# A change to a kernel

A Trainium2 kernel in raw Bass. Each change is traced through the code before it is run; then its result is given, and at the end why.

## The inputs

The reference program's inputs, by name, type and shape:

~~~text
L0_attn_x: float32 [2, 1024, 256]
L0_attn_slope_rate: float32 [16, 1, 1]
L0_attn_W_qkvu: float32 [1024, 256]
L0_attn_W_out: float32 [256, 256]
L0_ffn_wg: float32 [8, 256]
L0_ffn_sh_gate: float32 [512, 256]
L0_ffn_sh_up: float32 [512, 256]
L0_ffn_sh_down: float32 [256, 512]
L0_ffn_ex_gate: float32 [8, 512, 256]
L0_ffn_ex_up: float32 [8, 512, 256]
L0_ffn_ex_down: float32 [8, 256, 512]
L0_c: float32 [2, 256]
L0_wmod: float32 [256, 1536]
~~~

## The kernel

This version passes the check below. Parts that the changes do not touch are left out, as marked.

~~~python
import numpy as np
from contextlib import ExitStack
import concourse.bass as bass
from concourse import mybir
P = 128
B, S, D = 2, 1024, 256
KD = D // P
NH, DH = 16, 16
HP = P // DH
NT = B * S // P
NC = S // P
NE, FF, NSH = 8, 512, 8
KF = FF // P
TOP = 2
PIECE = KD * FF
NPIECE = 3
SLOT = 2 * NPIECE * PIECE
SECOND_DOWN = 3 * SLOT
HOMES = [x * SLOT + (2 * PIECE if x >= 3 else 0) for x in range(NE)]
FIRST_HOME = HOMES[-1] + SLOT
SHARED_AT = NE * SLOT + 4 * NH * P
NG = TOP * NT + NE - 1
ROW = 2 * D
LN_EPS, RMS_EPS = 1e-5, 1e-6
GT = 4
NA = 12
NF = NT + NG
N_IT = NT + 5
GN = GT * P
NV = 2 * (D + DH)
HALF = 2 * (3 * KD * GN) + 2 * GT * NV
RING = (5, 4, 7, 6)
NXG = 4
NXT = 3
PARTS_AT, SCALED_AT = (2, 9, 11, 13), (0, 1, 2, 3)
COPIES = NH + 7
PASSES = ((0, 0), (0, 1), (1, 0))
def build(nc, t):
    f32, bf16, i32, u32, u8 = mybir.dt.float32, mybir.dt.bfloat16, mybir.dt.int32, mybir.dt.uint32, mybir.dt.uint8
    ALU, ACT, AX = mybir.AluOpType, mybir.ActivationFunctionType, mybir.AxisListType
    ctx = ExitStack()
    with ctx:
        def sb(name, shape, dt=f32):
            return ctx.enter_context(nc.sbuf_tensor(name, shape, dt))
        def sem(name):
            return ctx.enter_context(nc.semaphore(name))
        wx = sb("wx", [P, SHARED_AT + SLOT], bf16)
        WX_AT = nc.lookup_mloc("wx").addr
        att = wx[:, 0:SHARED_AT].bitcast(f32)
        at = [0]
        def in_att(n):
            at[0] += n
            return att[:, at[0] - n:at[0]]
# ... lines 54 to 74 left out
        def keep(name):
            return kept[:, kept_at[name]:kept_at[name] + KEPT_PARTS[name]]
# ... lines 77 to 102 left out
        def carve(n, dt=f32):
            words = n if dt == f32 else n // 2
            used[0] += words
            return tmp[:, used[0] - words:used[0]] if dt == f32 else tmp[:, used[0] - words:used[0]].bitcast(dt)
        def two_t():
            return carve(2 * D).rearrange("p (a k n) -> p a k n", a=2, k=KD)
# ... lines 109 to 129 left out
        def at_tmp(word, n, dt=f32):
            return tmp[:, word:word + n] if dt == f32 else tmp[:, word:word + n].bitcast(dt)
        xT = [at_tmp(0, D, bf16), at_tmp(D, D, bf16), w_parts[:, KD * 4 * D - D:].bitcast(bf16)]
        sg = [at_tmp(516, FF), at_tmp(1540, FF)]
        hf = [at_tmp(1028, FF), at_tmp(5128, FF)]
        hs = [at_tmp(2052, FF, bf16), at_tmp(2564, FF, bf16)]
        xg = [at_tmp(w + i * (D + TOP), D + TOP, u32) for w in (3076, 4104) for i in range(2)]
        yb = [at_tmp(3592 + i * D, D) for i in range(2)]
        mark_low = [woutg[:].rearrange("p b k n -> p (b k n)").bitcast(bf16).rearrange("p (n m) -> p n m", n=NT),
                    w_parts[:, 0:NT * P // 2].bitcast(bf16).rearrange("p (n m) -> p n m", n=NT)]
# ... lines 140 to 144 left out
        def home(x, q):
            at_ = HOMES[x] + 2 * q * PIECE
            return wx[:, at_:at_ + 2 * PIECE].bitcast(f32)
# ... lines 148 to 151 left out
        def route(n, dt=f32):
            rused[0] += n
            a = rt[:, rused[0] - n:rused[0]]
            return a if dt == f32 else a.bitcast(dt)
        def route3(dt=f32):
            return route(NT * NE, dt).rearrange("p (t e) -> p t e", t=NT)
# ... lines 158 to 175 left out
        key, rank = route(NE), route(NE)
        ahead, turn_of = (route(NE * NE).rearrange("p (a b) -> p a b", a=NE) for _ in range(2))
        tiles_ahead = rest.rearrange("p t e -> p (t e)")[:, 0:NE * NE].rearrange("p (a b) -> p a b", a=NE)
        order_f = route(NE + 1)
        assert rused[0] <= KD * 4 * D - D
        order = sb("order", [1, NE + 1], i32)
        slot_of = sb("slot_of", [1, NG], i32)
        src_i = sb("src_i", [P, NG], u32)
        ustrict = sb("ustrict", [P, P], bf16)
        onesb = sb("onesb", [P, P], bf16)
        ps = ctx.enter_context(nc.psum_tensor("ps", [P, 8, 512], f32))
        def half(bank, at, n=P):
            return ps[:, bank, at:at + n]
        names = ("decay_tables_loaded lag_loaded ident_loaded u_weights_loaded decay_zeros decay_row_made decay_stored decay_loaded "
                 "idle_zeroed c_exp c_one c_inverse qkvu_loaded wout_loaded c_loaded tables_loaded wmod_cols_loaded wmod_rows_loaded "
                 "values_zeroed late_values_zeroed first_whole first_u_taken tables_made c_silu eps_set decays_made key_decay_made "
                 "woutg_made mod_cols mod_products mod_rows_taken mod_rows_stored mod_rows mod_sign mod_size mod_small "
                 "ln1_stats ln1_moments ln1_root ln1_inverse ln1_shift ln1_rows ln1_turned inputs_high part_low "
                 "projected u_taken v_taken qk_whole qk_high qkvu_high qkvu_low "
                 "q_masked q_summed q_decayed k_turned k_decayed scores weighted values_added "
                 "kv_product state_made state_masked state_decayed squares y_gated "
                 "out_product rms_root rms_inverse x1_made ln2_stats ln2_moments ln2_root ln2_inverse "
                 "ln2_shift ln2_rows h2_scaled h2_made h2_high h2_low h2_turned h2_taken logit_product "
                 "logits_taken counts_loaded expert_high expert_low "
                 "shared_loaded down_loaded shared_high shared_low routing routing_exp ranks rows_found "
                 "low_marked tile_marked marks_weighted gate_product "
                 "up_product gate_silu inner_made inner_high inner_low "
                 "weight_made down_product shared_taken result_made gate_difference gate_made x1_stored weights_stored rows_added "
                 "second_scaled shared_scaled x1_added base_stored last_taken last_loaded last_summed out_stored").split()
        s = {n: sem("s_" + n) for n in names}
        s_xg = [sem(f"s_xg{i}") for i in range(NXG)]
        s_turned = [sem(f"s_turned{i}") for i in range(NXT)]
        s_x = [sem(f"s_xin{g}") for g in range(NT // GT)]
        s_rows = [sem(f"s_rows{i}") for i in range(NT // 4)]
        s_ld = [sem(f"s_ld{q}") for q in range(NPIECE)]
        TURN_BANKS = ((0, 1), (2, 3))
        KT_BANK, OUT_BANK, O_BANK, H_BANK = 5, 4, 6, 7
        GATE_BANKS, UP_BANKS, DOWN_BANKS, FREE_BANK = (1, 3), (2, 5), (6, 4), 7
        block = ctx.enter_context(nc.Block())
        def wait(eng, name, value):
            if not isinstance(value, int) or value > 0:
                eng.wait_ge(s[name] if isinstance(name, str) else name, value)
        def token_group(i):
            return i // B + NT // GT // B * (i % B)
        def tile_of(n):
            c, b = n // B, n % B
            return c + NC * b, b, B * (c // GT) + b, c % GT
        def group_start(n):
            return (n // B) % GT == 0
        WHOLE = {}
        for kind, i in (("h", 0), ("h", 1), ("qk", 0), ("h", 2), ("qk", 1), ("h", 3), ("qk", 2), ("qk", 3)):
            for j in range(KD if kind == "h" else 2 * KD):
                WHOLE[kind, i, j] = len(WHOLE)
        def low_of(kind, i, j):
            return WHOLE[kind, i, j] + 1
        def zeros_beside(x, par):
            at_ = (DH, D)[par]
            return vz[x][:, :, at_:at_ + D].rearrange("p t (g z) -> p t g z", z=2 * DH)[:, :, :, 0:DH]
        def mine(n, last=NT):
            return 0 <= n < last
        NSTATE = NT - B
        def attention_over(e):
            e.wait_ge(s["logits_taken"], NT)
            e.wait_ge(s["h2_low"], NT)
            e.wait_ge(s["h2_high"], NT)
            e.wait_ge(s["h2_turned"], NT)
            e.wait_ge(s["x1_made"], NT)
        FIRST_RANK = 4
        def routed(f):
            return NA <= f < NA + NG
        def shared_of(f):
            return f if f < NA else f - NG
        def is_tile(f):
            return 0 <= f < NF
        def down_free(e, f):
            if routed(f - 2):
                wait(e, "result_made", f - 1 - NA)
            elif f - 2 < NA:
                wait(e, "shared_taken", f - 1)
            else:
                wait(e, "last_taken", shared_of(f - 2) + 1 - NA)
        def weights(part, low):
            return low * NPIECE * PIECE + part * PIECE
        def shared_part(whole_, at_):
            return whole_, wx[:, at_[0]:at_[0] + PIECE], wx[:, at_[1]:at_[1] + PIECE]
        def both_halves(c):
            return early_rows.rearrange("p (b c d) -> p b c d", b=B, d=D)[:, :, c:c + 2].rearrange("p b c d -> p b (c d)")
        SHARED_PARTS = [shared_part(both_halves(NC - 4), [SHARED_AT + weights(2, a) for a in range(2)]),
# ... lines 264 to 266 left out
        SHARED_PARTS_AT = PARTS_AT
        PIECES_AT = {NA - 4 + q: ((0, q),) for q in range(NPIECE)}
        PIECES_AT.update({NA - 1 + 4 * (x - 1) + q: ((x, q),) for x in range(1, NE) for q in range(NPIECE)})
        ROUTING_AT = {4: 13, 5: 2, 6: 6, 7: 7, 8: 5, 9: 5, 10: 4}
        EARLY_PICKS = 6
        RANK_AT, MARK_AT, FIND_AT, EXP_AT = 4, 6, 9, 5
        RT_PICKED, RT_BEHIND, RT_PLACED, RT_WEIGHTS, RT_ORDER, RT_COLUMNS, RT_SLOTS, RT_FLAGS = 23, 24, 36, 41, 47, 52, 57, 59
        @block.sync
        def _(e):
            xin = t["x"].rearrange("(t p) d -> p t d", p=P)
            def load_x(i):
                g = token_group(i)
                e.dma_start(xres[:, GT * g:GT * (g + 1), :], xin[:, GT * g:GT * (g + 1), :]).then_inc(s_x[i], 16)
# ... lines 280 to 320 left out
            def turn_rows(f):
                if routed(f):
                    j = f - NA
                    e.wait_ge(s_xg[j % NXG], 16 * (j // NXG + 1))
                    rows = xg[j % NXG][:, 0:D].bitcast(bf16)
                else:
                    g = shared_of(f)
                    e.wait_ge(s["h2_high"], g + 1)
                    e.wait_ge(s["h2_low"], g + 1)
                    rows = h2s[:, tile_of(g)[0]]
                wait(e, "up_product", f - NXT + 1)
                e.dma_start_transpose(xT[f % NXT].rearrange("p (m n) -> p m n", n=P), rows).then_inc(s_turned[f % NXT], 16)
            def load_expert(n, x):
                for q in range(NPIECE):
                    wait(e, s_ld[q], 16 * n)
                    e.dma_start(home(x, q), t["wexp"][x, :, q, :]).then_inc(s_ld[q], 16)
# ... lines 337 to 348 left out
                load_expert(x - 1, x)
                if x > 3:
                    turn_rows(x - 1)
            e.wait_ge(s["shared_low"], len(SHARED_PARTS))
            load_expert(NE - 1, 0)
            turn_rows(NE - 1)
            turn_rows(NE)
            out_of = t["out"][0:B * S, :].rearrange("(t p) d -> p t d", p=P)
            last_of = [slice(NA // B + NC * b, NC + NC * b) for b in range(B)]
            e.wait_ge(s["x1_made"], NT)
            for b in range(B):
                e.dma_start(out_of[:, last_of[b], :], xres[:, last_of[b], :]).then_inc(s["x1_stored"], 16)
            e.dma_start(t["out"][B * S:B * S + P, :], xres[:, 0, :]).then_inc(s["x1_stored"], 16)
            turn_rows(NE + 1)
            turn_rows(NE + 2)
            e.wait_ge(s["routing"], RT_WEIGHTS)
            e.dma_start(t["h2rows"][:, D:].rearrange("(t p) d -> p t d", p=P), w12.bitcast(u32)).then_inc(s["weights_stored"], 16)
            turn_rows(NE + 3)
            turned_behind = {NA - 6: (0,), NA - 5: (1,), NA - 4: (2, 3), NA - 3: (4,), NA - 1: (5,)}
            for g in range(NA):
                tile = tile_of(g)[0]
                e.wait_ge(s["x1_added"], g + 1)
                e.dma_start(out_of[:, tile, :], shared_out[:, tile]).then_inc(s["base_stored"], 16)
                for j in turned_behind.get(g, ()):
                    turn_rows(NA + j)
            for f in range(NA + 6, NF):
                turn_rows(f)
            e.wait_ge(s["rows_added"], 16 * NG)
            e.wait_ge(s["weight_made"], NG)
            e.wait_ge(s["result_made"], NG)
            for b in range(B):
                e.dma_start(last_sums[:, b::B], out_of[:, last_of[b], :]).then_inc(s["last_loaded"], 16)
            for i in range(NT - NA):
                e.wait_ge(s["last_summed"], i + 1)
                e.dma_start(out_of[:, tile_of(NA + i)[0], :], last_sums[:, i]).then_inc(s["out_stored"], 16)
            e.wait_ge(s["x1_stored"], 16 * (B + 1))
            e.wait_ge(s["base_stored"], 16 * NA)
            e.wait_ge(s["out_stored"], 16 * (NT - NA))
        @block.gpsimd
        def _(e):
            for par in range(2):
                e.memset(zeros_beside(0, par), 0.0).then_inc(s["values_zeroed"], 1)
            e.wait_ge(s["mod_rows"], 16)
            e.wait_ge(s["wout_loaded"], 16)
            e.wait_ge(s["scores"], 2)
            for b in range(B):
                e.tensor_tensor(woutg[:, b], wout, modr[:, b, 0:1, :].to_broadcast([P, KD, D]), ALU.mult).then_inc(s["woutg_made"], 1)
            def step_attention(n):
                h, w = n - 4, n - 1
                if mine(h):
                    p, b = h % 2, h % B
                    wait(e, "ln2_rows", h + 1)
                    e.tensor_tensor(xn2[:, p], xn2[:, p], modr[:, b, 2], ALU.mult).then_inc(s["h2_scaled"], 1)
                    wait(e, "h2_scaled", h + 1)
                    wait(e, "h2_turned", h - 1)
# ... lines 404 to 425 left out
                    e.tensor_tensor(h2s[:, tile, D:2 * D], h2[:, h % 2], h2s[:, tile, 0:D], ALU.subtract).then_inc(s["h2_low"], 1)
            def scale_down(b, part):
                if b == 1:
                    e.wait_ge(s["shared_scaled"], part + 1)
                elif part == 0:
                    e.wait_ge(s["down_loaded"], 16 * 2)
                else:
                    e.wait_ge(s["woutg_made"], B)
                e.tensor_tensor((first_down, raw_down)[b][part].rearrange("p (k n) -> p k n", n=D), raw_down[part].rearrange("p (k n) -> p k n", n=D),
                                modr[:, b, 3:4, :].to_broadcast([P, KF // 2, D]), ALU.mult).then_inc(s[("shared_scaled", "second_scaled")[b]], 1)
            for n in range(N_IT):
                step_attention(n)
                if n in SCALED_AT:
                    scale_down(SCALED_AT.index(n) // 2, SCALED_AT.index(n) % 2)
            e.wait_ge(s["second_scaled"], 2)
            e.tensor_tensor(modr[:, 1, 3], modr[:, 1, 3], modr[:, 0, 3], ALU.subtract).then_inc(s["gate_difference"], 1)
            def gather(j):
                if j < NXG + 2:
                    wait(e, "weight_made", j - NXG + 1)
                    if j >= NXG:
                        f = NA + j - NXG
                        e.wait_ge(s_turned[f % NXT], 16 * (f // NXT + 1))
                else:
                    e.wait_ge(s["result_made"], j - NXG - 1)
                e.indirect_dma_start(xg[j % NXG], None, t["h2rows"],
                                     bass.IndirectOffsetOnAxis(ap=src_i[:, j:j + 1], axis=0)).then_inc(s_xg[j % NXG], 16)
            def add_rows(j):
                wait(e, "rows_added", 16 * j)
                if j + NXG + 2 >= NG:
                    e.wait_ge(s["result_made"], j + 1)
                e.indirect_dma_start(t["out"], bass.IndirectOffsetOnAxis(ap=dst_i[:, j:j + 1], axis=0),
                                     yb[(NA + j) % 2], None, compute_op=ALU.add).then_inc(s["rows_added"], 16)
            def add_x1(g):
                tile = tile_of(g)[0]
                e.wait_ge(s["shared_taken"], g + 1)
                e.wait_ge(s["x1_made"], g + 1)
                e.tensor_tensor(shared_out[:, tile], shared_out[:, tile], xres[:, tile], ALU.add).then_inc(s["x1_added"], 1)
            for g in range(NA - 5):
                add_x1(g)
            e.wait_ge(s["rows_found"], 1)
            for i in range(NT // 4):
                e.wait_ge(s_rows[i], 64)
            e.wait_ge(s["weights_stored"], 16)
            gather(0)
            gather(1)
            add_x1(NA - 5)
            gather(2)
            gather(3)
            add_x1(NA - 4)
            add_x1(NA - 3)
            for j in range(NXG, NG + NXG):
                if j < NG:
                    gather(j)
                if j - NXG < 2:
                    add_x1(NA - 2 + j - NXG)
                if j == NXG + 2:
                    e.wait_ge(s["rows_found"], 2)
                    e.wait_ge(s["x1_stored"], 16 * (B + 1))
                    e.wait_ge(s["base_stored"], 16 * NA)
                if j >= NXG + 2:
# ... lines 486 to 489 left out
        def _(e):
# ... lines 491 to 500 left out
            def ln1_root(groups):
                for i in groups:
                    wait(e, "ln1_moments", GT * (i + 1))
                    e.activation(rs1[:, 0, GT * i:GT * (i + 1)], mv1[:, GT * i:GT * (i + 1), 1], ACT.Sqrt, bias=epst[:, 0:1]).then_inc(s["ln1_root"], 1)
            def weights_high(c):
                part = slice((3, 2, 0, 1)[c] * D, (3, 2, 0, 1)[c] * D + D)
                e.wait_ge(s["qkvu_loaded" if c else "u_weights_loaded"], 16)
                e.activation(w_hl[:, 0, :, part], wqkvu[:, :, part], ACT.Copy).then_inc(s["qkvu_high"], 1)
            def fill_whole(kind, i, j, src, func, **scaled):
                at_ = WHOLE[kind, i, j]
                wait(e, "part_low", at_ - 3)
                return e.activation(whole[:, at_ % 4], src, func, **scaled)
            def inputs(i):
                b = i % B
                e.wait_ge(s["ln1_turned"], GT * (i + 1))
                e.wait_ge(s["mod_cols"], 1)
                for k in range(KD):
                    src = ps[:, TURN_BANKS[i % 2][k], :]
                    scaled = dict(scale=modc[:, 1, k, b:b + 1], bias=modc[:, 0, k, b:b + 1])
                    fill_whole("h", i, k, src, ACT.Identity, **scaled).then_inc(s["inputs_high"], 1)
                    e.activation(h_hl[:, i, 0, k, :], src, ACT.Identity, **scaled).then_inc(s["inputs_high"], 1)
            def first_inputs():
                e.wait_ge(s["ln1_turned"], GT)
                e.wait_ge(s["mod_cols"], 1)
                for k in range(KD):
                    wait(e, "first_whole", k)
                    e.activation(h_hl[:, 0, 0, k, :], ps[:, TURN_BANKS[0][k], :], ACT.Identity, scale=modc[:, 1, k, 0:1],
                                 bias=modc[:, 0, k, 0:1]).then_inc(s["inputs_high"], 2)
            def take_first_u():
                for x in range(KD):
                    e.wait_ge(s["projected"], x + 1)
                    e.activation(ufeat[0][:, 0, x, :], ps[:, RING[x], :], ACT.Copy).then_inc(s["first_u_taken"], 1)
            def take_values(i):
                e.wait_ge(s[("values_zeroed", "late_values_zeroed")[i // 2]], 2)
                for x in range(2):
                    e.wait_ge(s["projected"], 8 * i + 2 + x + 1)
                    for y in range(2):
                        plain = vz[i // 2][:, GT * (i % 2) + 2 * x + y].rearrange("p (r z) -> p r z", r=2)[:, :, 0:D].rearrange(
                            "p r (g z) -> p g r z", g=8)[:, :, :, 0:DH]
                        e.activation(plain, half(RING[(8 * i + 2 + x) % 4], y * D, D).rearrange("p (g r z) -> p g r z", g=8, r=2),
                                     ACT.Copy).then_inc(s["v_taken"], 1)
            def queries_keys(i):
                for j in range(2 * KD):
                    e.wait_ge(s["projected"], 8 * i + 4 + j + 1)
                    src = ps[:, RING[(8 * i + 4 + j) % 4], :]
                    fill_whole("qk", i, j, src, ACT.Silu).then_inc(s["qk_whole"], 1)
                    dst = (q_hl, k_hl)[j // KD][i // 2][:, i % 2, 0, j % KD, :]
                    e.activation(dst, src, ACT.Silu).then_inc(s["qk_high"], 1)
            def mask_queries(n):
                _, b, i, j = tile_of(n)
                if group_start(n):
                    wait(e, "qk_high", 2 * KD * i + KD)
                    wait(e, "part_low", low_of("qk", i, KD - 1))
                if n == 0:
                    e.wait_ge(s["ln1_turned"], NT)
                wait(e, "scores", n - 1)
                for r in range(2):
                    e.activation(qz[:, n % 2, :, :, r, :], q_hl[i // 2][:, i % 2, :, :, j * P:(j + 1) * P], ACT.Copy,
                                 scale=parcol[:, r:r + 1]).then_inc(s["q_masked"], 1)
            def step_attention(n):
# ... lines 561 to 600 left out
                if n in SHARED_PARTS_AT:
# ... lines 602 to 604 left out
                    elif n == SHARED_PARTS_AT[1]:
                        e.wait_ge(s["second_scaled"], 2)
                        e.wait_ge(s["values_added"], NT // 2)
                        e.wait_ge(s["kv_product"], NT // 2)
                    else:
                        e.wait_ge(s["shared_loaded"], 16 * 2)
                    if n < SHARED_PARTS_AT[2]:
                        high, whole_ = (a_.rearrange("p (b n) -> p b n", b=B) if len(a_.shape) == 2 else a_ for a_ in (high, whole_))
                    e.activation(high, whole_, ACT.Copy).then_inc(s["shared_high"], 1)
                if mine(l):
# ... lines 615 to 619 left out
            def split_high(x, q):
                if q == 0:
                    if x == 0:
                        e.wait_ge(s["routing"], RT_ORDER)
                    loaded_at[x] = e.value_load(order[0:1, x + 1:x + 2], min_val=0, max_val=HOMES[-1])
                wait(e, "expert_low", NPIECE * x)
                e.wait_ge(s_ld[q], 16 * NE)
                to = loaded_at[x - 1] if x else FIRST_HOME
                e.activation(wx[:, bass.ds(to + weights(q, 0), PIECE)] if x else wx[:, to + weights(q, 0):to + weights(q, 0) + PIECE],
                             wx[:, bass.ds(loaded_at[x] + 2 * q * PIECE, 2 * PIECE)].bitcast(f32), ACT.Copy).then_inc(s["expert_high"], 1)
            def mark_places():
                e.wait_ge(s["tile_marked"], 1)
                e.activation(marked[:, :, 1], mark_tile, ACT.Copy, scale=dest_parts[:, 1, 0:1]).then_inc(s["marks_weighted"], 1)
            def take_shared(f):
                if is_tile(f) and not routed(f) and f < NF - 2:
                    g = shared_of(f)
                    wait(e, "down_product", f + 1)
                    e.wait_ge(s_rows[g // 4], 64)
                    e.activation(shared_out[:, tile_of(g)[0]], half(DOWN_BANKS[f % 2], 0, D), ACT.Copy).then_inc(
                        s["shared_taken" if f < NA else "last_taken"], 1)
            def make_weight(f):
                if is_tile(f) and routed(f):
                    j = f - NA
                    e.wait_ge(s_xg[j % NXG], 16 * (j // NXG + 1))
                    if j == 0:
                        e.wait_ge(s["routing"], RT_COLUMNS + 4)
                    w = xg[j % NXG][:, D:].bitcast(f32)
                    e.activation(slot_w[:, j:j + 1], w[:, 1:2], ACT.Identity, scale=second[:, j:j + 1],
                                 bias=w[:, 0:1]).then_inc(s["weight_made"], 1)
            def middle(f):
                if is_tile(f):
# ... lines 651 to 658 left out
                    wait(e, "inner_made", f + 1)
                    wait(e, "down_product", f - 1)
                    if f == 1:
                        e.wait_ge(s["out_product"], NT)
                    e.activation(hs[p][:, 0:FF], hf[p], ACT.Copy).then_inc(s["inner_high"], 1)
            def softmax():
                e.wait_ge(s["routing"], RT_BEHIND)
                e.activation(e2, behind, ACT.Exp).then_inc(s["routing_exp"], 1)
                e.activation(silu_back[:], epst[:, 0:1], ACT.Silu)
# ... lines 668 to 704 left out
        def _(e):
# ... lines 706 to 711 left out
            e.wait_ge(s["c_exp"], 1)
            e.tensor_scalar(cs[:], cs[:], 1.0, None, ALU.add).then_inc(s["c_one"], 1)
            e.wait_ge(s["c_one"], 1)
            e.reciprocal(cs[:], cs[:]).then_inc(s["c_inverse"], 1)
# ... lines 716 to 718 left out
            def tables():
                e.wait_ge(s["ident_loaded"], 16)
                e.wait_ge(s["tables_loaded"], 16)
                e.wait_ge(s["lag_loaded"], 16)
                e.tensor_copy(identb[:], ident[:]).then_inc(s["tables_made"], 1)
                e.tensor_copy(onesb[:], ones[:]).then_inc(s["tables_made"], 1)
                e.tensor_scalar(ustrict[:], lag, 1.0, None, ALU.is_ge).then_inc(s["tables_made"], 1)
            def moments(i):
                g = token_group(i)
                e.wait_ge(s_x[i], 16)
                for j in range(GT):
                    e.bn_stats(st1[:, GT * i + j, :], xres[:, GT * g + j, :]).then_inc(s["ln1_stats"], 1)
                e.wait_ge(s["ln1_stats"], GT * (i + 1))
                for j in range(GT):
                    e.bn_aggr(mv1[:, GT * i + j, :], st1[:, GT * i + j, :]).then_inc(s["ln1_moments"], 1)
# ... lines 734 to 747 left out
            def first_inputs():
                e.wait_ge(s["mod_cols"], 1)
                e.wait_ge(s["ln1_turned"], GT)
                for k in (1, 0):
                    wait(e, "inputs_high", 2 * (1 - k))
                    e.tensor_scalar(whole[:, WHOLE["h", 0, k]], ps[:, TURN_BANKS[0][k], :], modc[:, 1, k, 0:1], modc[:, 0, k, 0:1],
                                    ALU.mult, ALU.add).then_inc(s["first_whole"], 1)
                e.wait_ge(s["first_whole"], KD)
            def inputs_low(i):
                for k in range(KD):
                    e.wait_ge(s["inputs_high"], 2 * (KD * i + k + 1))
                    e.tensor_tensor(h_hl[:, i, 1, k, :], whole[:, WHOLE["h", i, k] % 4], h_hl[:, i, 0, k, :], ALU.subtract).then_inc(s["part_low"], 1)
            def take_u(i, parts=range(KD)):
                for x in parts:
                    e.wait_ge(s["projected"], 8 * i + x + 1)
                    if i == 2:
                        e.wait_ge(s["qkvu_low"], 4)
                    e.tensor_copy(ufeat[i // 2][:, i % 2, x, :], ps[:, RING[(8 * i + x) % 4], :]).then_inc(s["u_taken"], 1)
            def queries_keys_low(i, parts=range(2 * KD)):
                for j in parts:
                    e.wait_ge(s["qk_high"], 2 * KD * i + j + 1)
                    e.wait_ge(s["qk_whole"], 2 * KD * i + j + 1)
                    hl = (q_hl, k_hl)[j // KD][i // 2]
                    e.tensor_tensor(hl[:, i % 2, 1, j % KD, :], whole[:, WHOLE["qk", i, j] % 4],
                                    hl[:, i % 2, 0, j % KD, :], ALU.subtract).then_inc(s["part_low"], 1)
            def weights_low(c):
                part = slice((3, 2, 0, 1)[c] * D, (3, 2, 0, 1)[c] * D + D)
                e.wait_ge(s["qkvu_high"], c + 1)
                e.tensor_tensor(w_hl[:, 1, :, part], wqkvu[:, :, part], w_hl[:, 0, :, part], ALU.subtract).then_inc(s["qkvu_low"], 1)
            def mod_rows():
                e.wait_ge(s["mod_products"], 2)
                e.wait_ge(s["decay_stored"], 16)
                for a in range(2):
                    rows, signed, plain = at_rows[a], (0, 1)[a], (1, 0)[a]
                    src = ps[rows, 2 + a, :].rearrange("p (c n) -> p c n", c=2)
                    e.tensor_scalar(modrow[rows, plain], src[:, plain], float(a), None, ALU.add).then_inc(s["mod_small"], 1)
                    e.tensor_scalar(sgn[rows], src[:, signed], 0.0, 2.0, ALU.is_ge, ALU.mult).then_inc(s["mod_sign"], 1)
                for a in range(2):
# ... lines 786 to 790 left out
                for a in range(2):
                    rows = at_rows[a]
                    e.wait_ge(s["mod_rows_taken"], a + 1)
                    e.tensor_scalar(mag[rows], mag[rows], 0.25, None, ALU.max).then_inc(s["mod_size"], 1)
                for a in range(2):
                    rows, signed = at_rows[a], (0, 1)[a]
# ... lines 797 to 799 left out
            def decay_scores(n):
                wait(e, "scores", n + 1)
                wait(e, "values_added", n - 1)
                if n == 0:
                    e.wait_ge(s["decay_loaded"], 16 * NH)
                e.tensor_tensor(weighted[n % 2], ps[:, 0:4, :].rearrange("p j n -> p (j n)"),
                                decay.rearrange("p s n -> p (s n)"), ALU.mult).then_inc(s["weighted"], 1)
            loaded_at = {}
            def split_low(x, q):
                if q == 0:
                    e.wait_ge(s["routing"], RT_ORDER)
                    loaded_at[x] = e.value_load(order[0:1, x + 1:x + 2], min_val=0, max_val=HOMES[-1])
                e.wait_ge(s["expert_high"], NPIECE * x + q + 1)
                to = loaded_at[x - 1] if x else FIRST_HOME
                part = [wx[:, bass.ds(to + weights(q, a), PIECE)] if x else wx[:, to + weights(q, a):to + weights(q, a) + PIECE] for a in range(2)]
                e.tensor_tensor(part[1], wx[:, bass.ds(loaded_at[x] + 2 * q * PIECE, 2 * PIECE)].bitcast(f32), part[0],
                                ALU.subtract).then_inc(s["expert_low"], 1)
# ... lines 817 to 820 left out
            e.tensor_copy(modc[:, 0], pm[:, 0])
            e.tensor_scalar(modc[:, 1], pm[:, 1], 1.0, None, ALU.add).then_inc(s["mod_cols"], 1)
            weights_low(0)
            first_inputs()
# ... lines 825 to 849 left out
            def step_attention(n):
# ... lines 851 to 879 left out
                if mine(n, NSTATE):
# ... lines 881 to 883 left out
                    if n < B:
                        e.tensor_copy(state[:, b], new).then_inc(s["state_made"], 1)
                    else:
                        wait(e, "state_masked", n - 1)
                        wait(e, "state_decayed", KD * (n - 1))
# ... lines 889 to 905 left out
            def link(ins):
                ins.then_inc(s["routing"], 1)
                count[0] += 1
                e.wait_ge(s["routing"], count[0])
            def of_steps(a, first, last):
                return a.rearrange("p (b c) e -> p b c e" if len(a.shape) == 3 else "p (b c) -> p b c", b=B)[:, :, first:last]
            def picks(first, last):
                shape = [P, B, last - first, NE]
                logits, rest_, eq_, pick_, m1, m2 = (of_steps(a, first, last) for a in (logit[:], rest, eq, pick, m12[:, 0], m12[:, 1]))
                revb = rev.unsqueeze(1).unsqueeze(1).to_broadcast(shape)
                def first_largest(values, largest, mark, onehot):
                    largest, mark = of_steps(largest, first, last), of_steps(mark, first, last)
                    yield link(e.tensor_reduce(largest, values, AX.X, ALU.max))
                    yield link(e.tensor_tensor(eq_, values, largest.unsqueeze(3).to_broadcast(shape), ALU.is_equal))
                    yield link(e.tensor_tensor(pick_, eq_, revb, ALU.mult))
                    yield link(e.tensor_reduce(mark, pick_, AX.X, ALU.max))
                    yield link(e.tensor_tensor(onehot, revb, mark.unsqueeze(3).to_broadcast(shape), ALU.is_equal))
# ... lines 923 to 925 left out
            def routing():
# ... lines 927 to 933 left out
                counts = half(FREE_BANK, NT * NE, NE)
                yield link(e.tensor_scalar(left, counts, float(P - 1), None, ALU.add))
                yield link(e.tensor_scalar(tiles, left, -P, None, ALU.bitwise_and))
                yield link(e.tensor_tensor(key, tiles, rev, ALU.add))
                yield link(e.tensor_tensor(ahead, key.unsqueeze(1).to_broadcast([P, NE, NE]),
# ... lines 939 to 945 left out
                yield link(e.tensor_copy(slots_i, slots))
                yield link(e.tensor_scalar(first, slots_i, -P, None, ALU.bitwise_and))
                yield link(e.tensor_tensor(place, slots, first, ALU.subtract))
                assert count[0] == RT_PLACED
# ... lines 950 to 954 left out
                def marks_low(c):
                    return e.tensor_tensor(mark_low[c], iota.unsqueeze(1).to_broadcast([P, NT, P]),
                                           place[:, c * NT:(c + 1) * NT].unsqueeze(2).to_broadcast([P, NT, P]),
                                           ALU.is_equal).then_inc(s["low_marked"], 1)
                yield marks_low(0)
                e.wait_ge(s["routing_exp"], 1)
                yield link(e.tensor_scalar(den, e2, 1.0, None, ALU.add))
                yield link(e.reciprocal(w1, den))
                yield link(e.tensor_tensor(e2, e2, w1, ALU.mult))
# ... lines 964 to 975 left out
                yield link(e.tensor_tensor(tiles_end, base, tiles, ALU.add))
                yield link(e.tensor_scalar(passed, tiles_end, tile_col, None, ALU.is_le))
                yield link(e.tensor_reduce(rank_of, passed, AX.X, ALU.add))
                yield link(e.scalar_tensor_tensor(out=home_of, in0=eidx, scalar=rank_of, in1=order_f[:, 0:NE], op0=ALU.is_equal, op1=ALU.mult))
# ... lines 980 to 986 left out
                yield link(e.scalar_tensor_tensor(out=place_i, in0=dest, scalar=-float(P), in1=empty, op0=ALU.add, op1=ALU.add))
                yield e.tensor_scalar(src_i[:], place_i, B * S - 1, None, ALU.bitwise_and).then_inc(s["rows_found"], 1)
                yield link(e.tensor_scalar(second, place_i, B * S, None, ALU.is_ge))
                e.wait_ge(s["ranks"], 3)
                yield link(e.tensor_scalar(slot_of[:], half(FREE_BANK, P, NG)[0:1], 2.0, None, ALU.mult))
                assert count[0] == RT_SLOTS
                yield link(e.tensor_scalar(none_i, place_i, TOP * B * S, 1, ALU.bitwise_and, ALU.logical_shift_right))
                yield e.tensor_tensor(dst_i, none_i, src_i[:], ALU.add).then_inc(s["rows_found"], 1)
                yield link(e.tensor_scalar(batch, src_i[:], S, None, ALU.is_ge))
                assert count[0] == RT_FLAGS
            def make_inner(f):
                if is_tile(f):
                    p = f % 2
                    wait(e, "up_product", f + 1)
                    wait(e, "gate_silu", f + 1)
                    e.tensor_tensor(hf[p], ps[:, UP_BANKS[p], :], sg[p], ALU.mult).then_inc(s["inner_made"], 1)
            def inner_low(f):
                if is_tile(f):
                    q = f % 2
                    wait(e, "inner_high", f + 1)
                    e.tensor_tensor(hs[q][:, FF:2 * FF], hf[q], hs[q][:, 0:FF], ALU.subtract).then_inc(s["inner_low"], 1)
            def make_gate(f):
                if is_tile(f) and routed(f):
                    j = f - NA
                    wait(e, "result_made", j - 1)
                    if j == 0:
                        e.wait_ge(s["gate_difference"], 1)
                    e.scalar_tensor_tensor(out=gates[f % 2], in0=modr[:, 1, 3], scalar=batch[:, j:j + 1], in1=modr[:, 0, 3],
                                           op0=ALU.mult, op1=ALU.add).then_inc(s["gate_made"], 1)
            def take_result(f):
                if is_tile(f) and routed(f):
                    j = f - NA
                    wait(e, "down_product", f + 1)
                    wait(e, "rows_added", 16 * (j - 1))
                    wait(e, "gate_made", j + 1)
                    wait(e, "weight_made", j + 1)
                    e.scalar_tensor_tensor(out=yb[f % 2], in0=half(DOWN_BANKS[f % 2], 0, D), scalar=slot_w[:, j:j + 1], in1=gates[f % 2],
                                           op0=ALU.mult, op1=ALU.mult).then_inc(s["result_made"], 1)
            def sum_last(f):
                i = f - NA - NG
                e.wait_ge(s["last_loaded"], 16 * B)
                if f < NF - 2:
                    e.wait_ge(s["last_taken"], i + 1)
                    result = shared_out[:, tile_of(NA + i)[0]]
                else:
                    wait(e, "down_product", f + 1)
                    result = half(DOWN_BANKS[f % 2], 0, D)
                e.tensor_tensor(last_sums[:, i], result, last_sums[:, i], ALU.add).then_inc(s["last_summed"], 1)
            todo = routing()
            for n in range(N_IT):
                step_attention(n)
                if n >= NT:
                    make_inner(n - NT - 2)
                    inner_low(n - NT - 2)
                if n == NT + 1:
                    wait(e, "logits_taken", B * EARLY_PICKS)
                    for _ in range(5):
                        next(todo)
                if n == NT + 2:
                    for _ in range(6):
                        next(todo)
# ... lines 1048 to 1069 left out
        def _(e):
            def keep_busy(times):
                for _ in range(times):
                    e.matmul(ps[:, 3, :], idle_operand[:, 0:P], idle_operand, start=True, stop=True)
# ... lines 1074 to 1083 left out
            def turn(i):
                for j in range(GT):
                    n = GT * i + j
                    e.wait_ge(s["ln1_rows"], n + 1)
                    wait(e, "inputs_high", 2 * KD * (i - 1))
                    for k in range(KD):
                        ins = e.transpose(half(TURN_BANKS[i % 2][k], j * P), xn[:, n % (2 * GT), k * P:(k + 1) * P], ident[:])
                    ins.then_inc(s["ln1_turned"], 1)
# ... lines 1092 to 1094 left out
            def mod_rows():
                e.wait_ge(s["wmod_rows_loaded"], 16)
                e.wait_ge(s["inputs_high"], 2 * KD * NT // GT)
                for kk in range(KD):
                    for a in range(2):
                        ins = e.matmul(ps[at_rows[a], 2 + a, :], cs[:, kk, :], wmod[:, kk, 2 * D + 512 * a:2 * D + 512 * (a + 1)],
                                       start=kk == 0, stop=kk == KD - 1)
                ins.then_inc(s["mod_products"], 1)
            def bank_free(i, x):
                if x < 4:
                    wait(e, "qk_high", 2 * KD * (i - 1) + x + 1)
                elif x < 6:
                    wait(e, "u_taken" if i else "first_u_taken", KD * max(i - 1, 0) + x - 3)
                else:
                    wait(e, "v_taken", GT * i + 2 * (x - 5))
                if i == 0 and x == 1:
                    e.wait_ge(s["mod_cols"], 1)
            def project(i, x):
# ... lines 1113 to 1117 left out
                if x in (2, 3):
                    for y in range(2):
                        tile = slice((2 * (x - 2) + y) * P, (2 * (x - 2) + y + 1) * P)
                        for n in range(3 * KD):
                            kk, (a, w) = n // 3, PASSES[n % 3]
                            ins = e.matmul(half(bank, y * D, D), h_hl[:, i, a, kk, tile], w_hl[:, w, kk, 2 * D:3 * D],
                                           start=n == 0, stop=n == 3 * KD - 1)
                else:
                    col = (3 * D, 3 * D + P, None, None, 0, P, D, D + P)[x]
                    steps = [(kk, *PASSES[n]) for kk in range(KD) for n in range(3)]
                    if x == 0:
                        steps.sort(key=lambda at_: at_[1])
                    for n, (kk, a, w) in enumerate(steps):
                        if x == 0 and w == 0:
                            if a == 0:
                                e.wait_ge(s["inputs_high"], 2 * (KD * i + kk + 1))
                            else:
                                e.wait_ge(s["part_low"], low_of("h", i, kk))
                        ins = e.matmul(ps[:, bank, :], w_hl[:, w, kk, col:col + P], h_hl[:, i, a, kk, :],
# ... lines 1137 to 1171 left out
            TURN_BEHIND = {(0, 3): 1, (1, 1): 2, (1, 5): 3}
# ... lines 1173 to 1206 left out
            def turn_h2(h):
                wait(e, "h2_made", h + 1)
                wait(e, "logits_taken", h)
                for k in range(KD):
                    ins = e.transpose(half(H_BANK, k * P), h2[:, h % 2, k * P:(k + 1) * P], ident[:])
                ins.then_inc(s["h2_turned"], 1)
# ... lines 1213 to 1225 left out
            def logits(h):
                wait(e, "h2_taken", h + 1)
                for k in range(KD):
                    ins = e.matmul(half(H_BANK, D), h2T[:, h % 2, k, :], wg[:, k, :], start=k == 0, stop=k == KD - 1)
                ins.then_inc(s["logit_product"], 1)
# ... lines 1231 to 1258 left out
            def load_place(f):
                j = f - NA
                if j < FIRST_RANK:
                    slots_at[f] = FIRST_HOME
                    return
                if j == FIRST_RANK:
                    e.wait_ge(s["routing"], RT_SLOTS)
                e.reg_load(slot_reg, slot_of[0:1, j:j + 1])
                slots_at[f] = e.snap(slot_reg, min_val=0, max_val=2 * FIRST_HOME, guaranteed_mod_val=0, out_of_modulus=2 * PIECE)
            def weight(at_, off, n):
                if isinstance(at_, int):
                    return wx[:, at_ + off:at_ + off + n]
                return bytes_of[:, bass.ds(at_ + 2 * off, 2 * n)].bitcast(bf16)
            def addresses(at_, offs):
                if not isinstance(at_, int):
                    for off in offs:
                        e.compute_val(at_ + (2 * off + WX_AT))
            LAST_COLUMN = P - 1
            def gate_or_up(f, part):
                p = f % 2
                at_ = slots_at[f] if routed(f) else SHARED_AT
                e.wait_ge(s_turned[f % NXT], 16 * (f // NXT + 1))
                name, free = (("gate_product", "gate_silu"), ("up_product", "inner_made"))[part]
# ... lines 1282 to 1294 left out
            def down(f):
                p = f % 2
                at_ = slots_at.pop(f) if routed(f) else SHARED_AT
                wait(e, "inner_low", f + 1)
                if f == NA:
# ... lines 1300 to 1302 left out
                for n in range(3 * KF):
# ... lines 1304 to 1307 left out
                    ins = e.matmul(half(DOWN_BANKS[p], 0, D), hs[p][:, (KF * a + k) * P:(KF * a + k + 1) * P],
                                   wx[:, off:off + D] if second else weight(at_, weights(2, w) + k * D, D),
                                   start=n == 0, stop=n == 3 * KF - 1)
                ins.then_inc(s["down_product"], 1)
            def step(f):
                if is_tile(f):
# ... lines 1314 to 1325 left out
            def rank():
                e.wait_ge(s["routing"], RT_PICKED)
                e.matmul(half(FREE_BANK, 0, NT * NE), ustrict[:], picked, start=True, stop=False, skip_group_check=True)
                for k in range(1, NT):
                    e.matmul(half(FREE_BANK, k * NE, (NT - k) * NE), onesb[:], picked[:, 0:(NT - k) * NE],
                             start=False, stop=False, skip_group_check=True)
                for k in range(NT):
                    ins = e.matmul(half(FREE_BANK, NT * NE, NE), onesb[:], picked[:, k * NE:(k + 1) * NE],
                                   start=False, stop=k == NT - 1, skip_group_check=True)
                ins.then_inc(s["ranks"], 1)
            def turn_table():
                e.wait_ge(s["routing"], RT_COLUMNS)
                e.wait_ge(s["rows_found"], 1)
                e.matmul(half(FREE_BANK, P)[0:1, 0:NG], of_tile, ident[:, 0:NG], start=True, stop=True).then_inc(s["ranks"], 1)
            def find_rows():
                e.wait_ge(s["marks_weighted"], 2)
                for m in range(TOP * NT):
                    c, n = m // NT, m % NT
                    if n == 0:
                        e.wait_ge(s["low_marked"], c + 1)
                    ins = e.matmul(half(FREE_BANK, 0, 2 * NG), mark_low[c][:, n], marked[:, m].rearrange("p a j -> p (a j)"),
                                   start=m == 0, stop=m == TOP * NT - 1)
                ins.then_inc(s["ranks"], 1)
# ... lines 1349 to 1380 left out
KEPT_PARTS = dict(ident=P, ones=P, headm=KD * P, wg=KD * P, rev=NE, parcol=2, iota=P, tile_at=NG, tile_col=1, dest_parts=2 * TOP * NT, eidx=NE, eslot=NE)
KEPT = sum(KEPT_PARTS.values())
def constants():
    f = np.float32
    m = np.arange(P)
    same = (m[:, None] // DH == m[None, :] // DH).astype(f)
    return dict(
        lag=np.maximum(m[None, :] - m[:, None], 0).astype(f),
        minus=np.concatenate([np.tile(-np.arange(P + 1), (P, 1)), (m + 1 - P)[:, None]], 1).astype(f),
        headm=np.concatenate([same] * KD, 1),
        ident=np.eye(P, dtype=f),
        ones=np.ones((P, P), f),
        rev=np.tile(NE - np.arange(NE), (P, 1)).astype(f),
        parcol=(m[:, None] // DH % 2 == np.arange(2)[None, :]).astype(f),
        spare=np.broadcast_to(TOP * B * S + P + m[:, None], (P, NG)).astype(f),
        iota=np.tile(m, (P, 1)).astype(f),
        eidx=np.tile(np.arange(NE), (P, 1)).astype(f),
        eslot=np.tile(HOMES, (P, 1)).astype(f),
        tile_at=np.tile(P * np.arange(NG), (P, 1)).astype(f),
        tile_col=P * m[:, None].astype(f),
        dest_parts=np.concatenate([np.broadcast_to(np.arange(TOP * NT)[None, :] + 1, (P, TOP * NT)), np.broadcast_to(m[:, None], (P, TOP * NT))], 1).astype(f),
    )
def layout(i):
    def rows(w):
        return np.ascontiguousarray(w.reshape(-1, P, w.shape[-1]).transpose(1, 0, 2))
# ... lines 1406 to 1428 left out
def kernel(**inputs):
# ... lines 1430 to 1433 left out
    t = {n: nc.dram_tensor("in_" + n, a.shape, mybir.dt.from_np(a.dtype), kind="ExternalInput").ap()
         for n, a in arrays.items()}
    t["h2rows"] = nc.dram_tensor("h2rows", [B * S, D + TOP], mybir.dt.uint32).ap()
    t["decay_rows"] = nc.dram_tensor("decay_rows", [COPIES, NH, 2 * P], mybir.dt.float32).ap()
    t["mod"] = nc.dram_tensor("mod_rows", [B, 4 * D], mybir.dt.float32).ap()
    t["out"] = nc.dram_tensor("out", [B * S + P, D], mybir.dt.float32, kind="ExternalOutput").ap()
# ... lines 1440 to 1443 left out
~~~

## The check

Each version is built for the chip and then run in the instruction-level simulator with its race detector on. The run must end, and the outputs must be finite and agree with the reference within bounds. A version can fail by a data race, a semaphore race, a deadlock, NaN or inf, wrong values, a read of memory that it has not written, or a refusal by the build. The simulator fills memory that was never written with NaN and refuses most reads of bytes that still belong to an earlier tile. The race detector takes semaphore waits and drains, with what follows from them, as order. Queue order serves between TensorE's matmuls and transposes, except in the row-tile case below; on another engine it does not order a compute instruction's write after an earlier compute instruction's read, whatever the distance. It also counts as data races, when nothing orders them, two engines on one PSUM bank and 32-partition quadrant, reads included; two matmuls from different row tiles of one tiling mode into one bank and quadrant; and two Pool instructions in which different Q7 cores both read or both write the same 16 partitions, the cores being counted from each operand's start partition. A wait on an engine's compute instruction covers its earlier compute instructions. Most reads of SBUF or PSUM bytes last written under another tensor's name are refused, padding included.

## Change 1, to the kernel above

~~~diff
--- before.py
+++ after.py
@@ -450,7 +450,7 @@
                 e.indirect_dma_start(xg[j % NXG], None, t["h2rows"],
                                      bass.IndirectOffsetOnAxis(ap=src_i[:, j:j + 1], axis=0)).then_inc(s_xg[j % NXG], 16)
             def add_rows(j):
-                wait(e, "rows_added", 16 * j)
+                wait(e, "rows_added", 16 * (j - 1 if j < 4 else j))
                 if j + NXG + 2 >= NG:
                     e.wait_ge(s["result_made"], j + 1)
                 e.indirect_dma_start(t["out"], bass.IndirectOffsetOnAxis(ap=dst_i[:, j:j + 1], axis=0),
~~~

### Trace

1. The diff has one hunk, in `add_rows(j)` on the Pool queue. The wait on `rows_added` changes from `16 * j` to `16 * (j - 1)` for j = 0..3 and stays `16 * j` for j ≥ 4. It touches semaphore `rows_added`, the DRAM tensor `out` (accumulating indirect DMA), and the sources `yb[(NA + j) % 2]`. No shape, bank or index changes.

2. Values by j. j = 0: value -16, and the helper `wait` skips values that are not above 0, so there is no wait, as before (0). j = 1: value 0, skipped; before it was 16. j = 2: 16 instead of 32. j = 3: 32 instead of 48. j = 4: 64, unchanged. So add 1 can be issued while add 0 is in flight, add 2 while add 1 is, and add 3 while add 2 is.

3. Do the in-flight adds touch the same DRAM bytes? The destination rows come from `dst_i[:, j:j+1]`, built as `dst_i = none_i + src_i`, with `src_i` the place masked by `B * S - 1`, and `none_i` from `place_i & TOP*B*S >> 1`. TOP*B*S = 4096, shifted gives 2048 = B*S, so an empty place goes to a row from B*S on, among the P spare rows. A real place goes to its token row. Each token has two experts, and the tiles are sorted by expert, so tile 0 and tile 1 share a token only if they belong to different experts.

4. How many tiles does one expert occupy? 4096 picks over 8 experts average 512, which is four tiles; the padding is `tiles = (counts + 127) & -128`. If the first expert has four or more tiles, tiles 0..3 hold distinct tokens. The bound `j < 4` looks like that average. The counts come from input data, so an expert with fewer than 385 picks makes adds within 0..3 cross an expert boundary. The order of experts is set by `key = tiles + rev` and `ahead`, whose comparison is left out; the ranking by key suggests that the largest comes first.

5. If the largest is first: total tiles are at least 32 over 8 experts, so the largest has at least 4 tiles, by pigeonhole. Then tiles 0..3 belong to a single expert, whose tokens are distinct. `FIRST_RANK = 4` and `slots_at[f] = FIRST_HOME` for j < 4 confirm this: the first four tiles use the first home without consulting `slot_of`. The passing code therefore relies on the first expert owning tiles 0..3.

6. Spare rows: can tiles 0..3 contain empty places? The last tile of the first expert may, if it has exactly four tiles; then tile 3 alone holds padding. Only tile 3 writes spare rows among 0..3, and add 4 waits for 64, so earlier adds have finished. Pads inside one tile take rows by partition, `spare` being 4096 + P + m less the `-P` term, hence unique. So the real destinations of adds 0..3 are disjoint.

7. Does the race detector see those addresses? Destinations come from `dst_i`, data. The printed lines do not tell whether it takes the indirect DMA's actual rows or the whole `out` access pattern. On actual rows there is no overlap.

8. Next, the semaphore itself. Two DMAs in flight share `rows_added`. Add 2 waits for 16 while adds 0 and 1 may both be in flight. The Trainium skill's DMA page says each participating engine posts its own +1, so 16 can be met by a mixture: 8 from add 0 and 8 from add 1. No wait makes add 1 follow add 0: between them on Pool stand gather(j) calls, whose waits concern `result_made`, i.e. vector work, not add 0's completion. A wait that different increments can meet is outcome C.

9. Is add 0 ordered before add 1 by some other chain? `take_result(f)` waits `rows_added` ≥ 16*(j-1): j = 2 waits for 16, before writing `yb[0]`, which add 0 reads. That value was exact while only add 0 could be in flight; now add 1 may run beside it. Issue of add 1 follows gather(7), which needs `result_made` 2 only. So result 2 can overwrite `yb[0]` while add 0 still reads it, when the 16 is partly add 1's.

10. Could the loop hold add 1 back? At j = NXG + 3 the call is gather(7) then presumably add_rows(1) in the left-out lines; gather(7) waits `result_made` ≥ 2. Results 0 and 1 wait for no `rows_added` count, so add 1 is issued without waiting for add 0. Result 2 itself needs `rows_added` 16, so add 0 must land in part, but add 1 is issued without waiting for it. Nothing closes it.

11. Ranking: the destination rows of adds 0..3 appear disjoint, so a DRAM race is secondary, as is the `yb` overwrite that follows from the ambiguous count. The wait for 16 at add 2 and in `take_result(NA + 2)` is reachable by increments from two unordered DMAs on every schedule. The forecast is a failure reported as a semaphore race.

Verdict before the run: it fails with a semaphore race (chance of passing: 10 in 100).

### Result

The version failed with a semaphore race.

~~~text
SemaphoreRace: DVE (I-3441) waits for semaphore $212 s_rows_added >= 16, which can be met by Pool (I-694) (incremented it to 16) and also by Pool (I-701) (incremented it to 32): on hardware the wait may pass after either.
~~~

## Trying a fix

Steps 8 and 9 found this. The message's DVE wait for `s_rows_added >= 16` is `take_result`'s at j = 2; Pool I-694 is add 0 and I-701 add 1. The repair must count neighbouring adds apart, so each parity gets its semaphore, matching `yb`; the final sync wait covers both.

~~~diff
--- before.py
+++ after.py
@@ -201,5 +201,5 @@
                  "low_marked tile_marked marks_weighted gate_product "
                  "up_product gate_silu inner_made inner_high inner_low "
-                 "weight_made down_product shared_taken result_made gate_difference gate_made x1_stored weights_stored rows_added "
+                 "weight_made down_product shared_taken result_made gate_difference gate_made x1_stored weights_stored rows_added odd_rows_added "
                  "second_scaled shared_scaled x1_added base_stored last_taken last_loaded last_summed out_stored").split()
         s = {n: sem("s_" + n) for n in names}
@@ -374,5 +374,6 @@
             for f in range(NA + 6, NF):
                 turn_rows(f)
-            e.wait_ge(s["rows_added"], 16 * NG)
+            e.wait_ge(s["rows_added"], 16 * ((NG + 1) // 2))
+            e.wait_ge(s["odd_rows_added"], 16 * (NG // 2))
             e.wait_ge(s["weight_made"], NG)
             e.wait_ge(s["result_made"], NG)
@@ -451,9 +452,11 @@
                                      bass.IndirectOffsetOnAxis(ap=src_i[:, j:j + 1], axis=0)).then_inc(s_xg[j % NXG], 16)
             def add_rows(j):
-                wait(e, "rows_added", 16 * (j - 1 if j < 4 else j))
+                wait(e, ("rows_added", "odd_rows_added")[j % 2], 16 * (j // 2))
+                if j >= 4:
+                    wait(e, ("odd_rows_added", "rows_added")[j % 2], 16 * ((j + 1) // 2))
                 if j + NXG + 2 >= NG:
                     e.wait_ge(s["result_made"], j + 1)
                 e.indirect_dma_start(t["out"], bass.IndirectOffsetOnAxis(ap=dst_i[:, j:j + 1], axis=0),
-                                     yb[(NA + j) % 2], None, compute_op=ALU.add).then_inc(s["rows_added"], 16)
+                                     yb[(NA + j) % 2], None, compute_op=ALU.add).then_inc(s[("rows_added", "odd_rows_added")[j % 2]], 16)
             def add_x1(g):
                 tile = tile_of(g)[0]
@@ -1018,5 +1021,5 @@
                     j = f - NA
                     wait(e, "down_product", f + 1)
-                    wait(e, "rows_added", 16 * (j - 1))
+                    wait(e, ("rows_added", "odd_rows_added")[j % 2], 16 * (j // 2))
                     wait(e, "gate_made", j + 1)
                     wait(e, "weight_made", j + 1)
~~~

Add j waits for add j - 2 on its own semaphore, so no increment can stand in for a counted one; from j = 4 it also waits for add j - 1. The final counts are 20 and 19 adds, together NG = 39. The main risk is that the detector treats adds 0 to 3 as overlapping over all of `out`. A left-out wait on `rows_added` or one semaphore too many would also break it. Chance of passing: 72 in 100.

The patched version passed the check.

The run confirms that every wait on the split counts is exact for the detector and that adds 0 to 3 pass it while neighbours are unordered; the patched version was not run on a chip. The patch cures the fault. Each add among 1 to 3 may still overlap the one before it, so the change keeps what it set out to do, at the price of one more semaphore. No printed line still waits on `rows_added` with a count from before the split.

## Why change 1 failed

The rule behind the message, for DMAs sharing a semaphore: an increment that a wait does not count must be ordered after that wait or after the increments that it counts. Add 1's increments are ordered after neither the wait for 16 nor add 0's increments. In the kernel before the change, add 1 first waited for 16 and add 2 for 32. A count of `16 * k` on `rows_added` therefore meant that the first k adds had landed, on Pool as in `take_result`.

A chip could be harmed too: the Trainium skill's DMA page says that two DMAs in flight sharing one semaphore can let a wait pass before the earlier one has landed, and reports stale data measured from it. This kernel was not run on a chip.

The trace in hindsight. The forecast was right, by the real cause: steps 8 and 9 decided it and hold. Step 6 errs without consequence: if the largest expert has exactly four tiles, none has more than 512 picks, so 4096 picks fill all 32 tiles and tile 3 holds no padding.

Step 4's sentence that an expert with fewer than 385 picks makes adds 0 to 3 cross a boundary is false if the largest expert comes first, as step 5 shows. Steps 4 and 5 rested on the left-out comparison behind `ahead`, and step 10 on left-out calls of `add_rows`. The doubt of step 7 is settled for the check only in its outcome: the patched version still leaves neighbouring adds among 0 to 3 unordered, and the detector accepts it. That the rows are disjoint on a chip was not tested.

To carry over. When a wait between DMAs sharing a semaphore is loosened, recheck every wait on that semaphore, on other engines too: every increment that a wait does not count must be ordered after the wait or after the increments that it counts. Where that cannot be had, a semaphore for each in-flight slot keeps the counts apart. The increments that a wait does count need no order among themselves.
